# A change to a kernel

A Trainium2 kernel in raw Bass. Each change is traced through the code before it is run; then its result is given, and at the end why.

## The inputs

The reference program's inputs, by name, type and shape:

~~~text
x: float32 [6250, 256]
src: int32 [200000]
dst: int32 [200000]
edge_weight: float32 [200000]
L0_gnn_W: float32 [256, 256]
L0_mix_Wq: float32 [256, 256]
L0_mix_Wkv: float32 [512, 256]
L0_mix_Wproj: float32 [256, 256]
L0_mix_bproj: float32 [256]
L0_ffn_W_fx: float32 [256, 512]
L0_ffn_b_fx: float32 [512]
L0_ffn_W_x: float32 [256, 512]
L0_ffn_b_x: float32 [512]
L0_ffn_W_slice: float32 [64, 64]
L0_ffn_b_slice: float32 [64]
L0_ffn_W_q: float32 [64, 64]
L0_ffn_W_k: float32 [64, 64]
L0_ffn_W_v: float32 [64, 64]
L0_ffn_W_out: float32 [512, 256]
L0_ffn_b_out: float32 [256]
L0_ffn_temperature: float32 [1, 8, 1, 1]
L1_gnn_c1_w1: float32 [256, 256]
L1_gnn_c1_b1: float32 [256]
L1_gnn_c1_w2: float32 [256, 256]
L1_gnn_c1_b2: float32 [256]
L1_gnn_c1_g: float32 [256]
L1_gnn_c1_b: float32 [256]
L1_gnn_bn1_g: float32 [256]
L1_gnn_bn1_b: float32 [256]
L1_gnn_c2_w1: float32 [256, 256]
L1_gnn_c2_b1: float32 [256]
L1_gnn_c2_w2: float32 [256, 256]
L1_gnn_c2_b2: float32 [256]
L1_gnn_c2_g: float32 [256]
L1_gnn_c2_b: float32 [256]
L1_gnn_bn2_g: float32 [256]
L1_gnn_bn2_b: float32 [256]
L1_mix_wq: float32 [256, 256]
L1_mix_wk: float32 [256, 256]
L1_mix_wv: float32 [256, 256]
L1_mix_wo: float32 [256, 256]
L1_mix_bo: float32 [256]
L1_mix_ln_k_g: float32 [64]
L1_mix_ln_k_b: float32 [64]
L1_mix_ln_v_g: float32 [64]
L1_mix_ln_v_b: float32 [64]
L1_ffn_gamma: float32 [256]
L1_ffn_beta: float32 [256]
L1_ffn_Wr: float32 [256, 8]
L1_ffn_br: float32 [8]
L1_ffn_W1: float32 [8, 256, 512]
L1_ffn_b1: float32 [8, 512]
L1_ffn_W2: float32 [8, 512, 256]
L1_ffn_b2: float32 [8, 256]
~~~

## The kernel

This version passes the check below. Parts that the changes do not touch are left out, as marked.

~~~python
import concourse.bass as bass
from concourse import mybir
from contextlib import ExitStack, contextmanager
F32 = mybir.dt.float32
I32 = mybir.dt.int32
I16 = mybir.dt.int16
BF16 = mybir.dt.bfloat16
ALU = mybir.AluOpType
ACT = mybir.ActivationFunctionType
AX = mybir.AxisListType
P = 128
NODES = 6250
EDGES = 200000
C = 256
KC = C // P
TILES = -(-NODES // P)
LAST = NODES - (TILES - 1) * P
PADDED = TILES * P
# ... lines 19 to 25 stand in the diff
SUB_EDGES = 104
# ... lines 27 to 33 stand in the diff
VIRTUAL = 4 * SLOTS
DENSE_FROM = HYBRID_TRIPS * 4 * P * SUB
EPS = 1e-5
HEADS0, HD0 = 8, 32
SLICES, SH = 64, 8
HEADS1, HD1 = 4, 64
EXPERTS, HID = 8, 512
FT = HID // P
SLOT_TILES = (2 * PADDED + EXPERTS * (P - 1)) // P
# ... lines 43 to 48 left out
def start_at_two(engine, *sems):
    for s in sems:
        engine.sem_inc(s, 2)
# ... lines 52 to 55 left out
def carry(engine, k):
    engine.sem_inc(k.carried, 1)
# ... lines 58 to 138 left out
def stage(nc):
    sems = []
    with ExitStack() as ctx:
        def sem(name):
            sems.append(ctx.enter_context(nc.semaphore(name)))
            return sems[-1]
        sb = lambda name, shape, dt=F32: ctx.enter_context(nc.sbuf_tensor(name, shape, dt))
# ... lines 146 to 156 left out
def nodes(k, t, tiles=1):
    return k.sums_t[:, :, t * P:(t + tiles) * P] if isinstance(t, int) else k.sums_t[:, :, bass.ds(t * P, tiles * P)]
def setup_stage(nc, k):
    DC = CHUNKS * SUB
    E = SUB_EDGES
    with stage(nc) as (sb, pb, sem):
        dst = sb("dst", [P, GROUPS * SUB], I32)
        part = sb("part", [P, 2, GROUPS * SUB], I32)
        low = sb("low", [P, GROUPS * SUB], BF16)
        high = sb("high", [P, GROUPS * SUB], BF16)
        count_b = sb("count_b", [P, P, 16], BF16)
        low_hot = [sb(f"low_hot{u}", [P, P, 16], BF16) for u in range(2)]
# ... lines 169 to 196 left out
        s_part, s_lh, s_node, s_spans, s_turned, s_step, s_bounds, s_moved = (sem(n) for n in (
            "parts_int", "parts_ready", "nodes_ready", "spans_ready", "spans_turned", "bound_steps", "bounds_ready", "bounds_moved"))
        s_hot, s_free, s_deg, s_degs, s_r, s_half = (sem(n) for n in ("hot_ready", "hot_free", "deg_ready", "deg_copied", "root_ready", "half_ready"))
# ... lines 200 to 202 left out
        with nc.Block() as block:
            @block.sync
            def _(sp):
# ... lines 206 to 218 left out
                sp.dma_start(k.dense_code, code[0:E, :]).then_inc(s_stored, 16)
# ... lines 220 to 225 left out
            def _(pool):
# ... lines 227 to 231 left out
                for j in range(SUB):
                    nc.gpsimd.memset(offs[:, j:j + 1], float(OFFS[j])).then_inc(s_offs, 1)
# ... lines 234 to 250 left out
            def _(dve):
# ... lines 252 to 255 left out
                nc.vector.tensor_copy(low[:, :], part[:, 0, :]).then_inc(s_lh, 1)
# ... lines 257 to 276 left out
                for e, op in enumerate((ALU.min, ALU.max, ALU.max, ALU.min, ALU.min, ALU.max)):
                    valid = P if e < 3 else E
                    first = (e % 3) * P
                    nc.vector.tensor_reduce(spans_t[:, e:e + 1], turned[e // 3][0:CHUNKS, first:first + valid], AX.X, op).then_inc(s_step, 1)
# ... lines 281 to 284 left out
                nc.vector.tensor_scalar(late_t[:, 1:2], late_t[:, 0:1], float(WINDOW), None, ALU.is_ge).then_inc(s_step, 1)
                nc.vector.scalar_tensor_tensor(late_t[:, 3:4], late_t[:, 2:3], -3.0 * SLOT_W, spans_t[:, 3:4], ALU.mult, ALU.add).then_inc(s_step, 1)
                nc.vector.tensor_scalar(spans_t[:, 2:3], spans_t[:, 2:3], float(MARGIN + 1), None, ALU.add).then_inc(s_step, 1)
                dve.wait_ge(s_step, 11)
                nc.vector.tensor_scalar(bounds_i[:, 0, 0:1], spans_t[:, 0:1], float(MARGIN), None, ALU.add).then_inc(s_bounds, 1)
                nc.vector.tensor_scalar(bounds_i[:, 0, 1:2], spans_t[:, 0:1], float(MARGIN + WINDOW - OFFS[-1]), None, ALU.add).then_inc(s_bounds, 1)
                nc.vector.tensor_tensor(bounds_i[:, 0, 2:3], spans_t[:, 2:3], late_t[:, 1:2], ALU.mult).then_inc(s_bounds, 1)
                nc.vector.tensor_scalar(bounds_i[:, 1, 0:1], spans_t[:, 3:4], float(MARGIN), None, ALU.add).then_inc(s_bounds, 1)
                nc.vector.tensor_scalar(bounds_i[:, 1, 1:2], late_t[:, 3:4], float(MARGIN + SLOT_W), None, ALU.add).then_inc(s_bounds, 1)
                nc.vector.tensor_scalar(bounds_i[:, 1, 2:3], spans_t[:, 5:6], float(MARGIN + 1), None, ALU.add).then_inc(s_bounds, 1)
                dve.wait_ge(s_lh, 2)
                dve.wait_ge(s_iota, 1)
                with dve.Fori(0, TRIPS) as i:
                    for u in range(2):
# ... lines 299 to 302 left out
                        nc.vector.tensor_tensor(high_hot[u][:, :, :], count_b[:, 0:TILES, :],
                                                high[:, cols].unsqueeze(1).to_broadcast([P, TILES, 16]),
                                                ALU.is_equal).then_inc(s_hot, 1)
# ... lines 306 to 308 left out
                nc.vector.tensor_scalar(bound_f[:, :, :, 0], bound_i[:, :, :, 0], float(-MARGIN), None, ALU.add).then_inc(s_code, 1)
                nc.vector.tensor_scalar(bound_f[:, :, :, 1], bound_i[:, :, :, 1], float(SLOT_W // 2 - MARGIN), None, ALU.add).then_inc(s_code, 1)
# ... lines 311 to 317 left out
                nc.vector.tensor_scalar(inside[:, 0, :], within[:, 0, :], float(WINDOW), None, ALU.is_lt).then_inc(s_code, 1)
# ... lines 319 to 357 left out
            def _(pe):
                pe.sem_inc(s_free, 2)
# ... lines 360 to 365 left out
                with pe.Fori(0, TRIPS) as i:
                    for u in range(2):
                        pe.wait_ge(s_hot, 2 * i + u + 1)
# ... lines 369 to 374 left out
def steps_of(i, size, more=0):
    return slice(size * i + more, size * (i + 1) + more) if isinstance(i, int) else bass.ds(size * i + more, size)
class Gather:
    def __init__(self, nc, k, name, weighted, turn, sb, pb, sem):
        self.nc, self.k, self.weighted, self.turn = nc, k, weighted, turn
# ... lines 380 to 387 left out
        self.s_turn, self.s_equal, self.s_hot, self.s_total, self.s_by_node, self.s_turned, self.s_added = (sem(f"{name}_{n}") for n in (
# ... lines 389 to 397 left out
    def gather(self, pool):
        nc, k = self.nc, self.k
        with pool.Fori(0, HYBRID_TRIPS) as i:
            for b in range(2):
                pool.wait_ge(self.s_edge[b], 32 * i + 32)
                for j in range(2):
                    pool.wait_ge(self.s_free[j], 2 * i + b + 2)
                    pool.sem_inc(self.s_turn, 1)
# ... lines 406 to 410 left out
    def make_hot(self, dve, i, n):
        nc, b, j = self.nc, n // 2, n % 2
        mine = slice(SUB * j, SUB * (j + 1))
        shape = [P, SUB, WINDOW]
        hot = self.hot[:, j, :, :]
        if j == 0:
            dve.wait_ge(self.s_edge[b], 32 * i + 32)
        if not isinstance(i, int) or 4 * i + n > 0:
            dve.wait_ge(self.s_total, 4 * i + n)
        equal = nc.vector.tensor_tensor(hot, self.k.window_id[:, :].unsqueeze(1).to_broadcast(shape), self.within[b][:, mine].unsqueeze(2).to_broadcast(shape),
                                        ALU.is_equal)
        if self.weighted:
            equal.then_inc(self.s_equal, 1)
            dve.wait_ge(self.s_equal, 4 * i + n + 1)
            weight = self.edge[b][:, 2, mine].bitcast(F32).unsqueeze(2).to_broadcast(shape)
            equal = nc.vector.tensor_tensor(hot, hot, weight, ALU.mult)
        equal.then_inc(self.s_hot, 1)
    def first_node(self, dve, c):
        return dve.value_load(self.k.bounds[0:1, steps_of(3 * c, 1)], min_val=MARGIN, max_val=MARGIN + PADDED)
    def add(self, dve, i, n, count):
# ... lines 431 to 434 left out
        out = k.sums_all[:, :, bass.ds(first, WINDOW)]
        nc.vector.tensor_tensor(out, out, self.total[j][:, C:C + KC * WINDOW].rearrange("p (a n) -> p a n", a=KC), ALU.add).then_inc(self.s_added, 1)
    def copy_total(self, act, i, n):
        j = n % 2
        act.wait_ge(self.s_total, 4 * i + n + 2)
        act.sem_inc(self.s_free[j], 1)
        act.wait_ge(self.s_turned, 4 * i + n + 1)
        self.nc.scalar.activation(self.by_node[j][:, :], self.total[j][0:WINDOW, 0:C], ACT.Copy).then_inc(self.s_by_node, 1)
    def start_tensor(self, pe):
        pe.sem_inc(self.s_total, 1)
        pe.sem_inc(self.s_turned, 2)
        for j in range(2):
            pe.sem_inc(self.s_free[j], 2)
    def multiply(self, pe, i, n):
        b, j = n // 2, n % 2
        pe.wait_ge(self.s_hot, 4 * i + n + 1)
        pe.wait_ge(self.k.s_rows[j], 256 * (self.turn * HYBRID_TRIPS + i) + 128 * b + 128)
        for m in range(SUB):
            last = self.nc.tensor.matmul(self.total[j][0:WINDOW, 0:C], self.hot[:, j, m, :], self.rows[:, j, m, :], start=(m == 0), stop=(m == SUB - 1))
        last.then_inc(self.s_total, 1)
    def turn_total(self, pe, i, n):
# ... lines 456 to 458 left out
        for a in range(KC):
            last = self.nc.tensor.transpose(self.total[j][:, C + a * WINDOW:C + (a + 1) * WINDOW], self.by_node[j][:, a * P:(a + 1) * P], self.k.ident[0:WINDOW, 0:WINDOW])
        last.then_inc(self.s_turned, 1)
class Dense:
    def __init__(self, nc, k, name, weighted, s_added, sb, pb, sem):
        self.nc, self.k, self.weighted, self.s_added = nc, k, weighted, s_added
        E = SUB_EDGES
        spare = k.x[:, :, :].rearrange("p t c -> p (t c)")
        place = [0]
        def cut(n):
# ... lines 469 to 479 stand in the diff
            self.piece = [sb(f"{name}_piece{r}", [E, 4 * SUB], BF16) for r in range(3)]
# ... lines 481 to 488 stand in the diff
        sp.wait_ge(self.s_hot, 4 * s + 1)
        mine = steps_of(s, 4 * SUB)
        sp.dma_start(self.code[:, :], k.dense_code[:, mine]).then_inc(self.s_meta, 16)
        sp.dma_start(self.low[:, :], k.late_dram[1, 0:SUB_EDGES, steps_of(s, 4 * SUB, CHUNKS * SUB)]).then_inc(self.s_meta, 16)
        if self.weighted:
            sp.dma_start(self.weight[:, :].bitcast(I32), k.ins["dense_edges"][0:SUB_EDGES, 2, mine]).then_inc(self.s_meta, 16)
    def start_vector(self, dve):
        dve.sem_inc(self.s_hot, 1)
    def split_weights(self, dve, s):
        nc = self.nc
        for r in range(3):
            rest = self.weight if r == 0 else self.rest[r - 1]
            nc.vector.tensor_copy(self.piece[r][:, :], rest[:, :]).then_inc(self.s_piece, 1)
            if r < 2:
                dve.wait_ge(self.s_piece, 5 * s + 2 * r + 1)
# ... lines 504 to 525 stand in the diff
        first = dve.value_load(k.bounds[0:1, steps_of(3 * (4 * s + c + CHUNKS), 1)], min_val=MARGIN, max_val=MARGIN + PADDED)
        if c == 0:
            dve.wait_ge(self.s_turned, s + 1)
        dve.wait_ge(self.s_added, count + 1)
        out = k.sums_all[:, :, bass.ds(first, SLOTS)]
        more = self.out[:, C:C + KC * VIRTUAL].rearrange("p (a v) -> p a v", a=KC)[:, :, c * SLOTS:(c + 1) * SLOTS]
# ... lines 532 to 538 stand in the diff
    def copy_by_slot(self, act, s):
# ... lines 540 to 550 stand in the diff
            fill_bank(self.nc, self.bank[b], b, self.code_hot[u], self.heavy[u] if self.weighted else [self.low_hot[u]]).then_inc(self.s_bank, 1)
    def multiply(self, pe, s, first, last):
        if first == 0:
            pe.wait_ge(self.s_block, 12 * s + 15)
            if not isinstance(s, int) or s > 0:
                pe.wait_ge(self.s_added, 8 * s + 1)
        for t in range(first, last):
            product = self.nc.tensor.matmul(self.out[0:VIRTUAL, 0:C], self.block[:, t, :], self.k.rows[:, t, :], start=(t == 0), stop=(t == TILES - 1))
        if last == TILES:
            product.then_inc(self.s_out, 1)
    def turn(self, pe, s):
        pe.wait_ge(self.s_by_slot, s + 1)
# ... lines 563 to 566 left out
def fill_bank(nc, bank, b, code_hot, low_hots):
    subs = Dense.BANKS[b]
    for n, j in enumerate(subs):
        low, high = max(OFFS[j], b * SLOT_W), min(OFFS[j] + SLOT_W, (b + 1) * SLOT_W)
        for r, low_hot in enumerate(low_hots):
            last = nc.tensor.matmul(bank[:, (low - b * SLOT_W) * TILES:(high - b * SLOT_W) * TILES], low_hot[:, :, j],
                                    code_hot[:, j, (low - OFFS[j]) * TILES:(high - OFFS[j]) * TILES],
                                    start=(n == 0 and r == 0), stop=(n == len(subs) - 1 and r == len(low_hots) - 1), skip_group_check=True)
    return last
class Late:
    def __init__(self, nc, k, name, g, d, sem):
        self.nc, self.k, self.name, self.g, self.d = nc, k, name, g, d
        spare = k.x[:, :, :].rearrange("p t c -> p (t c)")
        place = [0]
        def cut(n):
            place[0] += n
            return spare[:, place[0] - n:place[0]]
        n = 2 * CHUNKS * SUB
        self.left, self.low, self.weight = (cut(n) for f in range(3))
        self.block = cut(TILES * SLOTS).rearrange("p (t v) -> p t v", v=SLOTS)
        self.code_hot = cut(CODES * SUB).rearrange("p (j c) -> p j c", j=SUB)
        self.low_hot = cut(P * SUB).rearrange("p (c j) -> p c j", j=SUB)
        self.by_slot = cut(C)[0:SLOTS]
        self.code = cut(SUB)
        self.s_load, self.s_v, self.s_p = (sem(f"{name}_late_{n}") for n in ("loaded", "vector", "tensor"))
    def load(self, sp):
# ... lines 593 to 596 left out
        sp.dma_start(self.low, k.late_dram[1]).then_inc(self.s_load, 16)
# ... lines 598 to 620 left out
    def vector(self, dve, added):
        nc, k, d = self.nc, self.k, self.d
        def body(w, c, values):
# ... lines 624 to 626 left out
            nc.vector.tensor_tensor(self.low_hot, k.low_id[:, :, :], self.low[:, mine].unsqueeze(1).to_broadcast([P, P, SUB]), ALU.is_equal).then_inc(self.s_v, 1)
            dve.wait_ge(self.s_v, v + 1)
            if d.weighted:
                nc.vector.tensor_tensor(self.low_hot, self.low_hot, self.weight[:, mine].unsqueeze(1).to_broadcast([P, P, SUB]), ALU.mult).then_inc(self.s_v, 1)
            else:
                dve.sem_inc(self.s_v, 1)
            nc.vector.tensor_scalar(self.left[:, mine], self.left[:, mine], float(-CODES), None, ALU.add).then_inc(self.s_v, 1)
            nc.vector.tensor_tensor(self.code_hot, k.code_id[:, :].unsqueeze(1).to_broadcast([P, SUB, CODES]), self.code.unsqueeze(2).to_broadcast([P, SUB, CODES]),
                                    ALU.is_equal).then_inc(self.s_v, 1)
# ... lines 636 to 647 left out
            dve.sem_inc(self.s_v, 1)
# ... lines 649 to 669 left out
def hybrid_stage(nc, k, name, weighted, turn, sb, pb, sem, work):
    g = Gather(nc, k, name, weighted, turn, sb, pb, sem)
    d = Dense(nc, k, name, weighted, g.s_added, sb, pb, sem)
# ... lines 673 to 681 left out
    def of_tile(tiles, n, do, *args):
        if n < len(tiles):
            do(*args, *tiles[n])
    with nc.Block() as block:
        @block.sync
        def _(sp):
            g.load_edges(sp, 0, 0)
            d.load_codes(sp, 0)
            work.load(sp, 0, 0, P)
            g.load_edges(sp, 0, 1)
            def body(i, tiles, more):
                if more:
                    d.load_codes(sp, i + 1)
                of_tile(tiles, 1, work.load, sp)
                if more:
                    g.load_edges(sp, i + 1, 0)
                if len(tiles) == 2:
                    work.load(sp, 2 * i + 2, 0, P)
                if more:
# ... lines 701 to 707 left out
        def _(dve):
            nc.vector.memset(k.sums_all[:, :, :], 0.0).then_inc(g.s_added, 1)
            d.start_vector(dve)
            g.make_hot(dve, 0, 0)
            g.make_hot(dve, 0, 1)
            for c in range(4):
                d.make_hot(dve, 0, c)
            def body(i, tiles, more):
                g.add(dve, i, 0, 8 * i)
# ... lines 717 to 722 stand in the diff
                of_tile(tiles, 0, work.vector, dve, 3)
                g.add(dve, i, 2, 8 * i + 2)
# ... lines 725 to 739 stand in the diff
        @block.scalar
        def _(act):
            for c in range(4):
                d.copy_block(act, 0, c)
            def body(i, tiles, more):
                g.copy_total(act, i, 0)
                of_tile(tiles, 0, work.scalar, act, 0)
                of_tile(tiles, 0, work.scalar, act, 1)
                g.copy_total(act, i, 1)
                of_tile(tiles, 0, work.scalar, act, 2)
                g.copy_total(act, i, 2)
                of_tile(tiles, 1, work.scalar, act, 0)
                d.copy_by_slot(act, i)
                of_tile(tiles, 0, work.scalar, act, 3)
                of_tile(tiles, 1, work.scalar, act, 1)
                if more:
                    d.copy_block(act, i + 1, 0)
                g.copy_total(act, i, 3)
                if more:
                    d.copy_block(act, i + 1, 1)
                of_tile(tiles, 1, work.scalar, act, 2)
                if more:
                    d.copy_block(act, i + 1, 2)
                    d.copy_block(act, i + 1, 3)
                of_tile(tiles, 1, work.scalar, act, 3)
            iterations(act, body)
            work.end_scalar(act)
        @block.tensor
        def _(pe):
            g.start_tensor(pe)
            d.start_tensor(pe)
            work.start_tensor(pe)
            for c in range(4):
                d.build(pe, 0, c)
            def body(i, tiles, more):
                g.multiply(pe, i, 0)
                of_tile(tiles, 0, work.tensor, pe, 0)
                d.multiply(pe, i, cuts[0], cuts[1])
                g.turn_total(pe, i, 0)
                of_tile(tiles, 0, work.tensor, pe, 1)
# ... lines 780 to 799 left out
                of_tile(tiles, 1, work.tensor, pe, 2)
                if more:
                    d.build(pe, i + 1, 2)
                of_tile(tiles, 1, work.tensor, pe, 3)
                if more:
# ... lines 805 to 809 left out
def residents(nc, k, ctx):
    sb = lambda name, shape, dt=F32: ctx.enter_context(nc.sbuf_tensor(name, shape, dt))
    k.carried = ctx.enter_context(nc.semaphore("carried_waits"))
    k.s_rows = [ctx.enter_context(nc.semaphore(f"rows_gathered{j}")) for j in range(2)]
    k.x = sb("x", [P, TILES, C])
    k.bounds = sb("bounds", [1, 6 * CHUNKS], I32)
    k.late_next = sb("late_next", [1, 2 * CHUNKS + 2], I32)
    k.window_id = sb("window_id", [P, WINDOW])
    k.low_id = sb("low_id", [P, P, SUB], BF16)
    k.code_id = sb("code_id", [P, CODES], BF16)
# ... lines 820 to 832 left out
    k.bn_scale = sb("bn_scale", [P, KC])
    k.bn_shift = sb("bn_shift", [P, KC])
    k.gate = sb("gate", [P, TILES, 2])
    k.slot = sb("slot", [P, TILES, 2], I32)
    k.expert_of = sb("expert_of", [P, SLOT_TILES], I32)
    k.s_scattered = ctx.enter_context(nc.semaphore("rows_scattered"))
    k.s_returned = [ctx.enter_context(nc.semaphore(f"rows_returned{u}")) for u in range(2)]
    k.s_stored = [ctx.enter_context(nc.semaphore(f"expert_rows_stored{u}")) for u in range(2)]
# ... lines 841 to 848 stand in the diff
    k.soft = wide[:, 0:TILES * 2 * C].rearrange("p (t c) -> p t c", c=2 * C)
def row_stats(nc, k, t):
    return nc.vector.bn_stats(at(k.raw, t), at(k.x, t))
def row_moments(nc, dve, k, s_step):
    done = [0]
    def step(instruction):
        instruction.then_inc(s_step, 1)
        done[0] += 1
# ... lines 857 to 883 left out
def keys_stage(nc, k):
    with stage(nc) as (sb, pb, sem):
# ... lines 886 to 903 left out
        s_xn, s_turned, s_xt, s_row, s_kv, s_neg, s_exp, s_val, s_key, s_sum = (sem(f"ky_{n}") for n in (
            "rows_ready", "rows_turned", "turned_copied", "table_row", "kv_ready", "negative_ready",
            "exp_ready", "value_copied", "key_ready", "context_added"))
        with nc.Block() as block:
            @block.sync
            def _(sp):
# ... lines 910 to 912 left out
                for u in range(2):
                    sp.sem_inc(s_kept[u], 16)
# ... lines 915 to 966 left out
            def _(pe):
# ... lines 968 to 996 left out
                pe.sem_inc(s_done, 1)
# ... lines 998 to 1001 left out
class Attention0:
    def __init__(self, nc, k, sb, pb, sem):
        self.nc, self.k = nc, k
        spare = k.slices[:, :, :].rearrange("p q c -> p (q c)")
# ... lines 1006 to 1024 left out
        (self.s_turned, self.s_t, self.s_q, self.s_neg, self.s_exp, self.s_phi, self.s_prod, self.s_den_sum, self.s_max, self.s_den, self.s_qn,
         self.s_qt, self.s_qnt, self.s_out, self.s_x, self.s_bias) = (sem(f"at_{n}") for n in (
# ... lines 1027 to 1035 left out
    def start_tensor(self, pe):
        for s in (self.s_turned, self.s_t, self.s_q, self.s_phi, self.s_qt, self.s_qnt, self.s_out, self.s_x):
            pe.sem_inc(s, 1)
        for s in self.s_stored:
            pe.sem_inc(s, 16)
# ... lines 1041 to 1046 left out
    def scalar(self, act, step, t, u, rows):
# ... lines 1048 to 1055 left out
        if step == 2:
            act.wait_ge(self.s_qt, t + 2)
            act.wait_ge(self.s_out, t + 1)
# ... lines 1059 to 1065 left out
    def vector(self, dve, step, t, u, rows):
# ... lines 1067 to 1085 left out
        if step == 3:
            dve.wait_ge(self.s_x_in[u], 8 * (t - u) + 16)
            dve.wait_ge(self.s_out, t + 2)
# ... lines 1089 to 1091 left out
    def tensor(self, pe, step, t, u, rows):
# ... lines 1093 to 1111 left out
        if step == 3:
# ... lines 1113 to 1116 left out
            last.then_inc(self.s_out, 1)
# ... lines 1118 to 1120 left out
def first_update_stage(nc, k):
    PART = 7
    with stage(nc) as (sb, pb, sem):
# ... lines 1124 to 1128 left out
        s_agg, s_out, s_x, s_stats, s_step, s_rstd = (
            sem(f"fu_{n}") for n in ("sums_copied", "out_ready", "x_updated", "stats_ready", "moment_steps", "rstd"))
        with nc.Block() as block:
# ... lines 1132 to 1168 left out
            def _(pe):
                start_at_two(pe, s_out)
                pe.wait_ge(s_w, 16)
                def head(t, u, i):
# ... lines 1173 to 1176 left out
                    last.then_inc(s_out, 1)
# ... lines 1178 to 1229 left out
def slices_stage(nc, k, token, logits):
    with stage(nc) as (sb, pb, sem):
# ... lines 1232 to 1240 left out
        s_one, s_xn, s_turned, s_xt, s_lg, s_biased, s_top, s_off, s_exp, s_sum, s_inv, s_soft, s_kept, s_tok, s_xk = (sem(f"sw_{n}") for n in (
            "ones_set", "rows_ready", "rows_turned", "turned_copied", "logits_ready", "bias_added", "maximum_ready", "maximum_subtracted",
            "exp_ready", "exp_summed", "sum_inverted", "softmax_ready", "softmax_kept", "tokens_added", "rows_copied"))
        by_head = lambda ap: ap.rearrange("p (h g) -> p h g", h=SH)
        wide = lambda ap: ap.unsqueeze(2).to_broadcast([P, SH, SLICES])
        with nc.Block() as block:
# ... lines 1247 to 1256 left out
            def _(dve):
# ... lines 1258 to 1264 left out
                def logits_less_maximum(t, u):
# ... lines 1266 to 1272 left out
                    nc.vector.tensor_tensor(by_head(logit[u][:, :]), by_head(logit[u][:, :]), wide(top[u][:, :]), ALU.subtract).then_inc(s_off, 1)
                def tail(t, u, rows):
# ... lines 1275 to 1281 left out
                    nc.vector.tensor_tensor(by_head(soft[u][:, :]), by_head(exp[u][:, :]), wide(den[u][:, 1, :]), ALU.mult).then_inc(s_soft, 1)
# ... lines 1283 to 1442 left out
def second_update_stage(nc, k):
    with stage(nc) as (sb, pb, sem):
# ... lines 1445 to 1450 left out
        s_soft, s_turned, s_copied, s_out, s_add, s_x, s_stats, s_step, s_rstd = (sem(f"su_{n}") for n in (
            "softmax_copied", "softmax_turned", "turned_copied", "out_ready", "out_added", "x_updated", "stats_ready", "moment_steps", "rstd"))
        with nc.Block() as block:
# ... lines 1454 to 1496 left out
            def _(pe):
# ... lines 1498 to 1504 left out
                def tail(t, u, rows):
# ... lines 1506 to 1509 left out
                    last.then_inc(s_out, 1)
                pipelined(pe, head, tail)
class Keys1:
# ... lines 1513 to 1525 left out
        self.s_turned, self.s_t, self.s_ps, self.s_bn, self.s_mv, self.s_eps, self.s_mid, self.s_root, self.s_rs, self.s_kv, self.s_sum = (sem(f"la_{n}") for n in (
            "row_turned", "turned_copied", "kv_products", "bn_ready", "variance_ready", "eps_added", "mean_subtracted", "root_ready",
            "scale_ready", "kv_ready", "product_added"))
# ... lines 1529 to 1536 left out
    def start_tensor(self, pe):
        for s in (self.s_turned, self.s_t, self.s_ps, self.s_mid, self.s_sum):
            pe.sem_inc(s, 1)
# ... lines 1540 to 1553 left out
    def vector(self, dve, step, t, u, rows):
        nc, kv, kv_ps, bn, mv, rs = self.nc, self.kv, self.kv_ps, self.bn, self.mv, self.rs
        by_head = lambda ap: ap.rearrange("p (h d) -> p h d", d=HD1)
        over = lambda ap: ap.unsqueeze(2).to_broadcast([P, 8, HD1])
        if step == 1:
            dve.wait_ge(self.s_ps, t + 2)
            for h in range(8):
                last = nc.vector.bn_stats(bn[:, h, :], kv_ps[:, HD1 * h:HD1 * (h + 1)])
            last.then_inc(self.s_bn, 1)
            dve.wait_ge(self.s_bn, t + 1)
            carry(dve, self.k)
            for h in range(8):
                last = nc.vector.bn_aggr(mv[:, h, :], bn[:, h, :])
            last.then_inc(self.s_mv, 1)
            dve.wait_ge(self.s_mv, t + 1)
# ... lines 1569 to 1575 stand in the diff
            dve.wait_ge(self.s_mid, t + 2)
            nc.vector.tensor_tensor(by_head(kv[:, :]), by_head(kv[:, :]), over(rs[:, 2, :]), ALU.mult).then_inc(self.s_kv, 1)
    def tensor(self, pe, step, t, u, rows):
        nc, k, kv, product = self.nc, self.k, self.kv, self.product
        if step == 0:
            pe.wait_ge(self.s_rows[u], 8 * (t - u) + 16)
            pe.wait_ge(self.s_mid, t + 1)
            for a in range(KC):
# ... lines 1584 to 1604 left out
def table1_stage(nc, k):
    with stage(nc) as (sb, pb, sem):
# ... lines 1607 to 1616 left out
        s_xn, s_turned, s_xt, s_h, s_pre, s_row = (sem(f"ta_{n}") for n in (
            "rows_ready", "rows_turned", "turned_copied", "products_ready", "bias_added", "table_row"))
        with nc.Block() as block:
            @block.sync
            def _(sp):
                sp.dma_start(w[:, :, :], k.ins["L1_gnn_c1_w1"].rearrange("(k p) n -> p k n", p=P)).then_inc(s_w, 16)
                sp.dma_start(b1[:, :], k.ins["L1_gnn_c1_b1"].partition_broadcast(P)).then_inc(s_w, 16)
                for u in range(2):
                    sp.sem_inc(s_kept[u], 16)
# ... lines 1626 to 1677 left out
def attention_matrix(nc, k, product, banks):
    spare = k.x[:, :, :].rearrange("p t c -> p (t c)")
    place = [0]
    def cut(n):
        place[0] += n
        return spare[:, place[0] - n:place[0]]
# ... lines 1684 to 1782 left out
def convolve_stage(nc, k, name, w2_in, b2_in, gamma1, beta1, gamma2, beta2, scale, shift, last=False):
    CHUNK = 448
    CHUNKS = PADDED // CHUNK
    SHORT = NODES - (CHUNKS - 1) * CHUNK
    chunk = lambda c: k.sums_t[:, :, c * CHUNK:(c + 1) * CHUNK] if isinstance(c, int) else k.sums_t[:, :, bass.ds(c * CHUNK, CHUNK)]
    with stage(nc) as (sb, pb, sem):
# ... lines 1789 to 1795 left out
        s_out, s_h, s_stats = (sem(f"{name}_{n}") for n in ("out_ready", "h_ready", "stats_ready"))
        with nc.Block() as block:
# ... lines 1798 to 1827 left out
            def _(pe):
                start_at_two(pe, s_out)
                pe.wait_ge(s_w, 32)
                def head(c, u, i):
# ... lines 1832 to 1835 left out
                    last.then_inc(s_out, 1)
# ... lines 1837 to 1854 left out
def table2_stage(nc, k, scale, shift):
    with stage(nc) as (sb, pb, sem):
# ... lines 1857 to 1862 left out
        s_w, s_h, s_out, s_pre, s_row = (sem(f"tb_{n}") for n in ("weights_loaded", "h_ready", "out_ready", "bias_added", "table_row"))
        with nc.Block() as block:
# ... lines 1865 to 1894 left out
            def _(pe):
                start_at_two(pe, s_out)
                pe.wait_ge(s_w, 32)
                def head(t, u, i):
# ... lines 1899 to 1902 left out
                    last.then_inc(s_out, 1)
                pipelined(pe, head, no_tail)
class Mix1:
    def __init__(self, nc, k, sb, pb, sem):
# ... lines 1907 to 1911 left out
        bank, spare = pb("as_bank"), pb("as_spare")
# ... lines 1913 to 1917 left out
        self.s_turned, self.s_t, self.s_out, self.s_x, self.s_bias = (sem(f"as_{n}") for n in (
# ... lines 1919 to 1924 left out
    def start_tensor(self, pe):
        for s in (self.s_turned, self.s_t, self.s_out, self.s_x):
            pe.sem_inc(s, 1)
        for s in self.s_stored:
            pe.sem_inc(s, 16)
# ... lines 1930 to 1935 left out
    def scalar(self, act, step, t, u, rows):
        nc = self.nc
        if step == 0:
            act.wait_ge(self.s_turned, t + 2)
            act.wait_ge(self.s_out, t + 1)
# ... lines 1941 to 1947 left out
    def vector(self, dve, step, t, u, rows):
        nc = self.nc
        if step == 1:
            dve.wait_ge(self.s_x_in[u], 8 * (t - u) + 16)
            dve.wait_ge(self.s_out, t + 2)
# ... lines 1953 to 1956 left out
    def tensor(self, pe, step, t, u, rows):
# ... lines 1958 to 1964 left out
        if step == 1:
# ... lines 1966 to 1969 left out
            last.then_inc(self.s_out, 1)
# ... lines 1971 to 1978 left out
        s_h, s_turned, s_res, s_relu, s_stats, s_step, s_rstd = (sem(f"tu_{n}") for n in (
            "h_ready", "turned", "residual_added", "relu_added", "stats_ready", "moment_steps", "rstd"))
# ... lines 1981 to 2022 left out
def router_stage(nc, k):
    E = EXPERTS
    with stage(nc) as (sb, pb, sem):
# ... lines 2026 to 2036 left out
        s_z, s_zg, s_xn, s_turned, s_xt, s_kept, s_lg, s_logit = (sem(f"ro_{n}") for n in (
            "z_ready", "scaled", "rows_ready", "rows_turned", "turned_copied", "turned_kept", "logits_ready", "bias_added"))
        with nc.Block() as block:
# ... lines 2040 to 2053 left out
            def _(dve):
# ... lines 2055 to 2066 left out
                def tail(t, u, rows):
                    ready(dve, s_lg, t)
                    nc.vector.tensor_tensor(at(logit, t), logits[u][:, 0:E], br[:, :], ALU.add).then_inc(s_logit, 1)
# ... lines 2070 to 2096 left out
def place_rows(nc, k, logit):
    E = EXPERTS
    wide3 = [P, TILES, E]
    with stage(nc) as (sb, pb, sem):
# ... lines 2101 to 2105 left out
        before = sb("pl_before", [P, P])
# ... lines 2107 to 2114 left out
        with nc.Block() as block:
            @block.vector
            def _(dve):
# ... lines 2118 to 2159 left out
                step(nc.vector.tensor_tensor(pos[:, :, :], pos[:, :, :], earlier[:, 0:TILES * E].rearrange("p (t e) -> p t e", e=E), ALU.add))
                step(nc.vector.tensor_tensor(pos[:, :, :], pos[:, :, :], base[:, 1, :].unsqueeze(1).to_broadcast(wide3), ALU.add))
                for r in range(2):
                    step(nc.vector.tensor_scalar(mask[:, :, :], rank[:, :, :], float(r), None, ALU.is_equal))
# ... lines 2164 to 2171 left out
                for e in range(1, E):
# ... lines 2173 to 2179 left out
            def _(pool):
                nc.gpsimd.memset(before[:, :], 0.0).then_inc(s_c, 1)
# ... lines 2182 to 2184 left out
                nc.gpsimd.affine_select(out=before[:, :], in_=before[:, :], compare_op=ALU.is_ge, fill=1.0, base=0,
                                        pattern=[[-1, P]], channel_multiplier=1).then_inc(s_c, 1)
            @block.tensor
            def _(pe):
                pe.wait_ge(s_m, 1)
                pe.wait_ge(s_c, 3)
                for bank, weights in ((earlier, before), (in_tile, k.ones)):
                    nc.tensor.matmul(bank[:, 0:TILES * E], weights[:, :], mask[:, :, :].rearrange("p t e -> p (t e)"),
                                     start=True, stop=True).then_inc(s_p, 1)
def experts_stage(nc, k):
    with stage(nc) as (sb, pb, sem):
        place = [0]
        def cut(n):
            place[0] += n
            return k.wide[:, place[0] - n:place[0]]
        w1 = cut(EXPERTS * KC * HID).rearrange("p (e k n) -> p e k n", e=EXPERTS, k=KC)
        b1 = cut(EXPERTS * HID).rearrange("p (e n) -> p e n", e=EXPERTS)
# ... lines 2202 to 2208 stand in the diff
def scatter_stage(nc, k, w1, w2, b1, s_w):
    with nc.Block() as block:
        @block.sync
        def _(sp):
            for e in range(EXPERTS):
                sp.dma_start(w1[:, e], k.ins["L1_ffn_W1"][e].rearrange("(k p) n -> p k n", p=P)).then_inc(s_w, 16)
                sp.dma_start(b1[:, e], k.ins["L1_ffn_b1"][e].partition_broadcast(P)).then_inc(s_w, 16)
                sp.dma_start(w2[:, e], k.ins["L1_ffn_W2"][e].rearrange("(k p) n -> p k n", p=P)).then_inc(s_w, 16)
# ... lines 2217 to 2223 left out
def multiply_stage(nc, k, cut, w1, w2, b1, b2, s_w):
    with stage(nc) as (sb, pb, sem):
        rows = [cut(C) for u in range(2)]
        rows_t = [cut(C).rearrange("p (a n) -> p a n", a=KC) for u in range(2)]
        pre = [cut(HID) for u in range(2)]
        hid = [cut(HID) for u in range(2)]
        hid_t = [cut(HID).rearrange("p (f n) -> p f n", f=FT) for u in range(2)]
        y = [cut(C) for u in range(2)]
# ... lines 2232 to 2237 left out
        s_turned, s_rows_t, s_up, s_pre, s_hid, s_ht, s_hid_t, s_down, s_y, s_done = (sem(f"ex_{n}") for n in (
            "rows_turned", "turned_copied", "up_ready", "bias_added", "hidden_ready", "hidden_turned", "hidden_copied", "down_ready", "y_ready", "y_stored"))
# ... lines 2240 to 2243 left out
        with nc.Block() as block:
# ... lines 2245 to 2253 left out
            def _(pool):
                start_at_two(pool, s_done)
                with pool.Fori(0, SLOT_TILES // 2) as i:
                    for u in range(2):
# ... lines 2258 to 2261 left out
                        pool.sem_inc(s_done, 1)
# ... lines 2263 to 2331 left out
def return_stage(nc, k):
    ROUND = 7
    ROUNDS = TILES // ROUND
    with stage(nc) as (sb, pb, sem):
# ... lines 2336 to 2341 left out
        s_out = [sem(f"rt_stored{u}") for u in range(2)]
# ... lines 2343 to 2350 left out
        with nc.Block() as block:
# ... lines 2352 to 2365 left out
            def _(act):
                act.sem_inc(s_both, 2 * ROUND)
# ... lines 2368 to 2372 left out
            def _(dve):
                def add(r, u, i):
# ... lines 2375 to 2378 left out
                    dve.wait_ge(s_out[u], 16 * i + 16)
# ... lines 2380 to 2391 left out
            def _(sp):
                for u in range(2):
                    sp.sem_inc(s_out[u], 16)
                def store(r, u, i):
                    sp.wait_ge(s_both, ROUND * r + 3 * ROUND)
                    if isinstance(r, int):
                        first, whole = r * ROUND * P, (TILES - 1) * P
                        sp.dma_start(k.out[first:whole, :].rearrange("(t p) c -> p t c", p=P), both[u][:, 0:ROUND - 1, :]).then_inc(s_out[u], 16)
                        sp.dma_start(k.out[whole:NODES, :], both[u][0:LAST, ROUND - 1, :]).then_inc(s_out[u], 16)
                    else:
                        sp.dma_start(k.out[bass.ds(r * ROUND * P, ROUND * P), :].rearrange("(t p) c -> p t c", p=P), both[u][:, :, :]).then_inc(s_out[u], 16)
                rounds(sp, store)
                sp.wait_ge(s_out[0], 16 + 16 * (ROUNDS // 2 + 2))
                sp.wait_ge(s_out[1], 16 + 16 * (ROUNDS // 2))
# ... lines 2406 to 2412 left out
def gps_two_layers(nc, ins, out):
# ... lines 2414 to 2426 left out
    with ExitStack() as ctx:
        residents(nc, k, ctx)
        setup_stage(nc, k)
        wide_residents(nc, k, ctx)
# ... lines 2431 to 2434 left out
        with ExitStack() as ffn:
            k.w_slice = ffn.enter_context(nc.sbuf_tensor("w_slice", [P, KC, 2 * C], F32))
            k.b_slice = ffn.enter_context(nc.sbuf_tensor("b_slice", [P, 2 * C], F32))
# ... lines 2438 to 2449 left out
def kernel(**inputs):
    import numpy as np
    import concourse.bacc as bacc
    from concourse.bass_utils import run_bass_kernel_spmd as run
    i = {n: np.asarray(a) for n, a in inputs.items()}
    def by_column(a, fill):
        flat = np.full(GROUPS * SUB * P, fill, a.dtype)
        flat[:EDGES] = a
        return flat.reshape(GROUPS * SUB, P)
    def twice(w):
        m = np.zeros((P, P), w.dtype)
        m[:64, :64] = w
        m[64:, 64:] = w
        return m
    def blocks(n):
        return np.kron(np.eye(P // n, dtype=np.float32), np.ones((n, n), np.float32))
    src, dst, weight = (by_column(a, f) for a, f in ((i["src"], 0), (i["dst"], PADDED - 1), (i["edge_weight"], 0)))
# ... lines 2467 to 2476 stand in the diff
    x = np.zeros((PADDED, C), i["x"].dtype)
    x[:NODES] = i["x"]
    channels = lambda a: a.reshape(KC, P).T
    arrays = {
        "x_in": x, "edges": edges.transpose(0, 3, 1, 2), "dst_cols": dst.T, "gather_edges": gather, "dense_edges": dense, "blocks32": blocks(32), "blocks64": blocks(64),
        "L0_mix_WqT": i["L0_mix_Wq"].T, "L0_mix_WkvT": i["L0_mix_Wkv"].T, "L0_mix_WprojT": i["L0_mix_Wproj"].T,
        "L0_ffn_W_xT": i["L0_ffn_W_x"].T, "L0_ffn_b_x4": i["L0_ffn_b_x"].reshape(4, P).T, "pair_slice": twice(i["L0_ffn_W_slice"]),
        "b_slice8": np.tile(i["L0_ffn_b_slice"], SH), "pair_qkv": np.stack([twice(i["L0_ffn_W_" + n]) for n in "qkv"]),
        "temperature": i["L0_ffn_temperature"].reshape(-1),
        "bn_rows": np.stack([channels(i["L1_gnn_" + n]) for n in ("c1_b2", "c1_g", "c1_b", "bn1_g", "bn1_b", "c2_b2", "c2_g", "c2_b", "bn2_g", "bn2_b")]),
        "L1_mix_wkvT": np.concatenate([i["L1_mix_wk"].T, i["L1_mix_wv"].T], 1), "L1_mix_woT": i["L1_mix_wo"].T,
        "key_g2": np.tile(i["L1_mix_ln_k_g"], 2), "key_b2": np.tile(i["L1_mix_ln_k_b"], 2),
        "val_gb2": np.stack([np.tile(i["L1_mix_ln_v_g"], 2), np.tile(i["L1_mix_ln_v_b"], 2)], 1),
    }
    arrays = {n: np.ascontiguousarray(arrays.get(n, i.get(n))) for n in _INS}
    nc = bacc.Bacc("TRN2", target_bir_lowering=False, num_devices=1)
    ins = {n: nc.dram_tensor(f"in_{n}", a.shape, mybir.dt.from_np(a.dtype), kind="ExternalInput").ap() for n, a in arrays.items()}
    out = nc.dram_tensor("out", (NODES, C), F32, kind="ExternalOutput").ap()
# ... lines 2495 to 2497 left out
~~~

## The check

Each version is built for the chip and then run in the instruction-level simulator with its race detector on. The run must end, and the outputs must be finite and agree with the reference within bounds. A version can fail by a data race, a semaphore race, a deadlock, NaN or inf, wrong values, a read of memory that it has not written, or a refusal by the build. The simulator fills memory that was never written with NaN and refuses most reads of bytes that still belong to an earlier tile.

## Change 1, to the kernel above

~~~diff
--- before.py
+++ after.py
@@ -19,7 +19,7 @@
 SUB = 8
 TRIPS = -(-EDGES // (P * SUB * 4))
 GROUPS = 4 * TRIPS
-WINDOW = 64
+WINDOW = 32
 MARGIN = 32
 HYBRID_TRIPS = 27
 SUPERS = 27
@@ -27,7 +27,7 @@
 CHUNKS = 4 * SUPERS
 SLOT_W = 10
 SLOTS = 3 * SLOT_W
-OFFS = (0, 0, 3, 6, 10, 13, 17, 20)
+OFFS = (0, 0, 1, 5, 10, 11, 15, 20)
 CODES = SLOT_W * TILES
 CENTRE = CODES // 2
 NO_CODE = CENTRE + 5
@@ -469,11 +469,13 @@
             place[0] += n
             return spare[:, place[0] - n:place[0]]
         self.block = cut(TILES * VIRTUAL).rearrange("p (t v) -> p t v", v=VIRTUAL)
-        self.code_hot = [cut(CODES * SUB // 2).bitcast(BF16).rearrange("p (j c) -> p j c", j=SUB)[0:E] for u in range(2)]
-        self.low_hot = [cut(P * SUB // 2).bitcast(BF16).rearrange("p (c j) -> p c j", j=SUB)[0:E] for u in range(2)]
+        self.uses, self.before = ((0, 1, 0, 1), (-2, -1, 0, 1)) if weighted else ((0, 1, 2, 0), (-1, -3, -2, 0))
+        self.code_hot = [cut(CODES * SUB // 2).bitcast(BF16).rearrange("p (j c) -> p j c", j=SUB)[0:E] for u in range(max(self.uses) + 1)]
         self.by_slot = cut(C)[0:VIRTUAL]
+        self.low_hot = [sb(f"{name}_low_hot{u}", [E, P, SUB], BF16) for u in range(1 if weighted else 3)]
         self.code = sb(f"{name}_code", [E, 4 * SUB])
         self.low = sb(f"{name}_low", [E, 4 * SUB])
+        self.low_b = sb(f"{name}_low_b", [E, 4 * SUB], BF16)
         self.weight = sb(f"{name}_weight", [E, 4 * SUB]) if weighted else None
         if weighted:
             self.rest = [sb(f"{name}_rest{r}", [E, 4 * SUB]) for r in range(2)]
@@ -481,8 +483,9 @@
             self.heavy = [[sb(f"{name}_heavy{u}{r}", [E, P, SUB], BF16) for r in range(3)] for u in range(2)]
         self.bank = [pb(f"{name}_bank{b}") for b in range(3)]
         self.out = pb(f"{name}_dense")
-        self.s_meta, self.s_low, self.s_piece, self.s_hot, self.s_bank, self.s_block, self.s_out, self.s_by_slot, self.s_turned = (sem(f"{name}_{n}") for n in (
-            "codes_loaded", "low_ready", "pieces_ready", "dense_hot", "bank_built", "block_copied", "dense_out", "by_slot_copied", "by_slot_turned"))
+        self.s_meta, self.s_low_b, self.s_low, self.s_piece, self.s_hot, self.s_bank, self.s_block, self.s_out, self.s_by_slot, self.s_turned = (sem(f"{name}_{n}") for n in (
+            "codes_loaded", "low_rounded", "low_ready", "pieces_ready", "dense_hot", "bank_built", "block_copied", "dense_out", "by_slot_copied", "by_slot_turned"))
+    FIRST_BANK = 9
     META = 3
     def load_codes(self, sp, s):
         k = self.k
@@ -504,22 +507,25 @@
                 nc.vector.tensor_tensor(self.rest[r][:, :], rest[:, :], self.piece[r][:, :], ALU.subtract).then_inc(self.s_piece, 1)
                 dve.wait_ge(self.s_piece, 5 * s + 2 * r + 2)
     def make_hot(self, dve, s, c):
-        nc, u, E = self.nc, c % 2, SUB_EDGES
+        nc, u, E = self.nc, self.uses[c], SUB_EDGES
         if c == 0:
             dve.wait_ge(self.s_meta, 16 * (3 if self.weighted else 2) * (s + 1))
+            nc.vector.tensor_copy(self.low_b[:, :], self.low[:, :]).then_inc(self.s_low_b, 1)
+            dve.wait_ge(self.s_low_b, s + 1)
             if self.weighted:
                 self.split_weights(dve, s)
-        dve.wait_ge(self.s_bank, 12 * s + 3 * c + 1)
+        dve.wait_ge(self.s_bank, 12 * s + 3 * self.before[c] + 3 + self.FIRST_BANK)
+        low_hot = self.low_hot[0 if self.weighted else u]
         mine = slice(c * SUB, (c + 1) * SUB)
         over = lambda buf: buf[:, mine].unsqueeze(1).to_broadcast([E, P, SUB])
-        nc.vector.tensor_tensor(self.low_hot[u], self.k.low_id[0:E], over(self.low), ALU.is_equal).then_inc(self.s_low, 1)
+        nc.vector.tensor_tensor(low_hot[:, :, :], self.k.low_id[0:E], over(self.low_b), ALU.is_equal).then_inc(self.s_low, 1)
         for j in range(SUB):
             last = nc.vector.tensor_scalar(self.code_hot[u][:, j, :], self.k.code_id[0:E, :], self.code[:, c * SUB + j:c * SUB + j + 1], None, ALU.is_equal)
         if self.weighted:
             dve.wait_ge(self.s_low, 4 * s + c + 1)
             dve.wait_ge(self.s_piece, 5 * s + 5)
             for r in range(3):
-                last = nc.vector.tensor_tensor(self.heavy[u][r][:, :, :], self.low_hot[u], over(self.piece[r]), ALU.mult)
+                last = nc.vector.tensor_tensor(self.heavy[u][r][:, :, :], low_hot[:, :, :], over(self.piece[r]), ALU.mult)
         last.then_inc(self.s_hot, 1)
     def add(self, dve, s, c, count):
         k = self.k
@@ -532,7 +538,7 @@
         self.nc.vector.tensor_tensor(out, out, more, ALU.add).then_inc(self.s_added, 1)
     def copy_block(self, act, s, c):
         for b in range(3):
-            act.wait_ge(self.s_bank, 12 * s + 3 * c + b + 5)
+            act.wait_ge(self.s_bank, 12 * s + 3 * c + b + 1 + self.FIRST_BANK)
             first = c * SLOTS + b * SLOT_W
             self.nc.scalar.activation(self.block[:, :, first:first + SLOT_W], self.bank[b][:, 0:CODES].rearrange("p (v t) -> p t v", t=TILES),
                                       ACT.Copy).then_inc(self.s_block, 1)
@@ -540,11 +546,11 @@
         act.wait_ge(self.s_out, s + 1)
         self.nc.scalar.activation(self.by_slot, self.out[0:VIRTUAL, 0:C], ACT.Copy).then_inc(self.s_by_slot, 1)
     def start_tensor(self, pe):
-        pe.sem_inc(self.s_bank, 4)
+        pe.sem_inc(self.s_bank, self.FIRST_BANK)
         pe.sem_inc(self.s_block, 3)
     BANKS = ((0, 1, 2, 3), (4, 2, 3, 5, 6), (7, 5, 6))
     def build(self, pe, s, c):
-        u = c % 2
+        u = self.uses[c]
         pe.wait_ge(self.s_hot, 4 * s + c + 2)
         for b in range(3):
             pe.wait_ge(self.s_block, 12 * s + 3 * c + b + 1)
@@ -717,6 +723,7 @@
                 g.make_hot(dve, i, 2)
                 of_tile(tiles, 0, work.vector, dve, 1)
                 g.add(dve, i, 1, 8 * i + 1)
+                of_tile(tiles, 0, work.vector, dve, 2)
                 g.make_hot(dve, i, 3)
                 if more:
                     d.make_hot(dve, i + 1, 0)
@@ -725,15 +732,19 @@
                 if more:
                     g.make_hot(dve, i + 1, 0)
                     d.make_hot(dve, i + 1, 1)
+                    if not weighted:
+                        d.make_hot(dve, i + 1, 2)
                 of_tile(tiles, 1, work.vector, dve, 1)
+                if more:
+                    d.make_hot(dve, i + 1, 2 if weighted else 3)
+                of_tile(tiles, 1, work.vector, dve, 2)
                 for c in range(4):
                     d.add(dve, i, c, 8 * i + 3 + c)
-                if more:
-                    d.make_hot(dve, i + 1, 2)
                 g.add(dve, i, 3, 8 * i + 7)
                 if more:
                     g.make_hot(dve, i + 1, 1)
-                    d.make_hot(dve, i + 1, 3)
+                    if weighted:
+                        d.make_hot(dve, i + 1, 3)
                 of_tile(tiles, 1, work.vector, dve, 3)
             iterations(dve, body)
             late.vector(dve, 8 * SUPERS)
@@ -841,8 +852,8 @@
     k.mix1 = k.mix0
     k.s_back = [ctx.enter_context(nc.semaphore(f"rows_back{r}")) for r in range(TILES // BACK)]
 def wide_residents(nc, k, ctx):
-    k.wide = wide = ctx.enter_context(nc.sbuf_tensor("wide", [P, TILES * 2 * C + KC * (MARGIN + WINDOW)], F32))
-    n = KC * (MARGIN + PADDED + WINDOW)
+    k.wide = wide = ctx.enter_context(nc.sbuf_tensor("wide", [P, TILES * 2 * C + KC * (MARGIN + 64)], F32))
+    n = KC * (MARGIN + PADDED + 64)
     k.sums_all = wide[:, 0:n].rearrange("p (a n) -> p a n", a=KC)
     k.sums_t = k.sums_all[:, :, MARGIN:]
     k.rows = wide[:, n:n + TILES * C].rearrange("p (t c) -> p t c", c=C)
@@ -1569,7 +1580,7 @@
             nc.vector.tensor_scalar(rs[:, 0, :], mv[:, :, 1], EPS, None, ALU.add).then_inc(self.s_eps, 1)
             dve.wait_ge(self.s_sum, t + 1)
             nc.vector.tensor_tensor(by_head(kv[:, :]), by_head(kv_ps[:, :]), over(mv[:, :, 0]), ALU.subtract).then_inc(self.s_mid, 1)
-        if step == 3:
+        if step == 2:
             dve.wait_ge(self.s_root, t + 1)
             nc.vector.reciprocal(rs[:, 2, :], rs[:, 1, :]).then_inc(self.s_rs, 1)
             dve.wait_ge(self.s_rs, t + 1)
@@ -2202,7 +2213,7 @@
         w2 = sb("ex_w2", [P, EXPERTS, FT, C])
         s_w = sem("ex_weights_loaded")
         scatter_stage(nc, k, w1, w2, b1, s_w)
-        place[0] = KC * (MARGIN + PADDED + WINDOW)
+        place[0] = KC * (MARGIN + PADDED + 64)
         b2 = cut(EXPERTS * C).rearrange("p (e n) -> p e n", e=EXPERTS)
         multiply_stage(nc, k, cut, w1, w2, b1, b2, s_w)
         return_stage(nc, k)
@@ -2467,10 +2478,11 @@
     edges = np.stack([a.view(np.int32).reshape(2 * TRIPS, 16, P) for a in (src, dst, weight)], 1)[:2 * HYBRID_TRIPS]
     gather = np.stack([a.view(np.int32)[:CHUNKS * SUB].T for a in (src, dst, weight)], 1)
     dense = np.zeros((P, 3, CHUNKS * SUB), np.int32)
-    dense[:, 1, :] = NODES
+    spare = NODES + np.arange(CHUNKS * SUB * SUB_EDGES - EDGES + DENSE_FROM, dtype=np.int32) // 32
     dense[SUB_EDGES:, 1, :] = 1 << 20
     for f, a in enumerate((i["src"], i["dst"], i["edge_weight"])):
         a = np.ascontiguousarray(a[DENSE_FROM:]).view(np.int32)
+        a = np.concatenate([a, spare if f == 1 else 0 * spare])
         flat = dense[:SUB_EDGES, f, :].T.reshape(-1)
         flat[:len(a)] = a
         dense[:SUB_EDGES, f, :] = flat.reshape(CHUNKS * SUB, SUB_EDGES).T
~~~

### Trace

1. Hunks, in diff order.
 - `WINDOW` 64→32: `hot`, `window_id`, `by_node`, the two transposes in `total`, the late bounds.
 - `OFFS`: the slot ranges used by `fill_bank`.
 - Dense init: `uses`, `before`, up to three `code_hot`; `low_hot` leaves the cut of `k.x` for its own SBUF (one buffer weighted, three otherwise); new `low_b`, `s_low_b`, `FIRST_BANK = 9`.
 - `make_hot`, `copy_block`, `start_tensor`, `build`: new buffer indices and `s_bank` counts.
 - Vector body: new `work.vector` step 2 calls, earlier dense `make_hot` calls.
 - `wide_residents` and `place[0]`: literal 64. Keys1: step 3 → 2.
 - Host: padding edges of `dense_edges`.

2. `WINDOW`. `total[j][0:WINDOW, 0:C]` is now [32,256]. The transposes take columns 256..288 and 288..320, inside the 512 fp32 of one bank. Each reads `by_node[j][:, a*P:(a+1)*P]`, [32,128], against `ident[0:32,0:32]`, so each output is [128,32]. The rearrange in `g.add` covers C..C+64. `wide` keeps its size through the literal 64: a first node of at most `MARGIN + PADDED` plus 32 or `SLOTS`=30 columns ends within MARGIN+PADDED+64. In the late bounds, `MARGIN + WINDOW - OFFS[-1]` = 44 is positive, and `inside` uses the same `WINDOW`. Nodes past the window remain late work.

3. `OFFS` = 0,0,1,5,10,11,15,20, width 10. Bank 0 (slots 0..10): j=0 and 1 full, j=2 1..10, j=3 5..10. Bank 1: j=4 full, j=2 10..11, j=3 10..15, j=5 11..20, j=6 15..20. Bank 2: j=7 full, j=5 20..21, j=6 20..25. `BANKS` lists exactly these, and each list's first entry spans the full bank, so `start` covers every column later accumulated. 490 columns fit a 512-column bank.

4. Space in `k.x`: 49*256 = 12544 words. Unweighted: block 49*120 = 5880, three `code_hot` of 1960 = 5880, `by_slot` 256; total 12016, which fits. Weighted: 5880+3920+256 = 10056. New SBUF: an unweighted stage gains 3*2048+64 bytes and loses 2048 of `hot`, if that has its two-buffer shape; the weighted stage gains about as much as it loses. The full total cannot be formed from the printed lines.

5. Does Late, which cuts the same `k.x`, now overlap something live? Late places three 1728 = 5184, block to 6654, `code_hot` to 10574, `low_hot` to 11598, `by_slot` to 11854, code to 11862. Unweighted Dense `by_slot` is now 11760..12016, so Late's `code` newly overlaps it. The last reader of Dense `by_slot` is the tensor `turn` of super 26. `late.vector(dve, 8 * SUPERS)` follows `d.add`, whose c==0 call waits `s_turned` at `s + 1`, so vector writes there follow that read.

6. `s_bank` counts. It starts at 9, and build (s,c) ends at 9+12s+3(c+1). `make_hot` waits 12s+3*before+12, meaning build (s,before) has finished.
 - Weighted (-2,-1,0,1): s=0 waits 6, 9, 12, 15. Buffers 0,1,0,1 are each reused two chunks later, and the wait names exactly that earlier build.
 - Unweighted uses (0,1,2,0), before (-1,-3,-2,0): chunk 0 follows chunk 3 of s-1 on buffer 0; chunk 1 follows chunk 1 of s-1 (-3); chunk 2 follows chunk 2 (-2); chunk 3 follows chunk 0. At s=0 the waits are 9, 3, 6, 12. Middle s=13: 165, 159, 162, 168, where build (12,3) gives 9+144+12 = 165. Last s=26: 321, 315, 318, 324; build (25,3) gives 321 and build (26,0) gives 324.
 - `copy_block` waits 12s+3c+b+10: the b-th fill of that chunk. The tensor engine is the only printed incrementer.

7. Weighted `low_hot` is one buffer. Written at chunk c+1 while heavy(c) reads it? In the prologue chunk 1's `s_bank` wait of 9 is already met, so no semaphore lies between heavy(0)'s third product and the next `is_equal`. Both are vector instructions. The PSUM page gives that queue strict order, and the Vector page says the next op does not start until the previous pipe empties; its warning concerns a read after a write, not a write after a read. The reader has consumed its last input by then, so the bytes are safe. The detector's handling of this pair is not printed, a residual doubt. The dangerous direction, `low_hot` into heavy, has `dve.wait_ge(self.s_low, 4 * s + c + 1)`.

8. `low_b`. Written by `tensor_copy`, then `dve.wait_ge(self.s_low_b, s + 1)` before the first `is_equal`. Rewriting at s+1 comes after `s_meta`, whose DMA waits `s_hot` at 4(s+1)+1, every hot of super s. That also protects `low` and the pieces. Compared values are ids below 128, exact in bf16. The unweighted tensor engine reads `low_hot[u]` with `u = self.uses[c]` on both sides.

9. Deadlock in the new vector order? Unweighted trip i: dense hots 0, 1, 2 of i+1, vector(1,1), hot 3, vector(1,2), then `d.add`. Hot 3 needs build (i+1,0); weighted hot 2 needs the same build. That build needs hot 0, issued earlier, and banks freed by copies of (i,3) in an earlier trip. Its place in the tensor order is in left-out lines, but it comes before `d.build(pe, i + 1, 2)`, and nothing printed makes it wait on `d.add(i)`. `d.multiply(i+1)`, which does, is in the next trip.

10. Keys1 step 2 waits `s_root` at t+1. The root's scalar step is left out. If at step 2 or earlier, for tile 0 it follows `copy_total(i, 1)`, which needs only hots 0 and 1, so vector step 2 before `g.make_hot(dve, i, 3)` is safe. For tile 1, `scalar` step 2 follows `copy_block(i+1, 1)`, needing dense hot 1, issued already. Scalar step 3 would be a risk for tile 0, as it follows `copy_by_slot`; no printed line puts the root there.

11. Data order in Keys1: `s_mid` t+2 comes from step 1 of the same tile, and the multiply still increments `s_kv`. The next step 1 overwrites `kv` after `s_sum` t+1. `rs[:, 2, :]` is read after `s_rs`. The other work classes' printed `vector` branches test steps 1 and 3; step 2 does nothing there on printed lines.

12. Host. Capacity 108*8*104 = 89856; edges from 110592 leave 89408, so `spare` has 448 entries, nodes 6250..6263, below 6272. The concatenated length equals `flat` exactly. Padding rows carry src 0 and weight 0 and land only in padded nodes. Rows past 104 keep 1<<20.

13. No fault is certain. The riskiest new access is the unweighted reuse of `code_hot[0]` by chunks 0 and 3, closed by `dve.wait_ge(self.s_bank, 12 * s + 3 * self.before[c] + 3 + self.FIRST_BANK)`. Remaining doubts are the weighted `low_hot` rewrite in step 7 and the unseen order in steps 9 and 10. A pass is forecast.

Verdict before the run: it passes the check (chance of passing: 71 in 100).

### Result

The version failed with a data race.

~~~text
RaceCondition: Single-core race (core 0)
WRITE(e1_low_hot0) without proper synchronization with prior op READ(e1_low_hot0) which is DVE instruction #3926, but this WRITE is only synchronized with DVE instructions through #3915.
Prior Instruction I-5717 : DVE TensorTensor out=[dt.bfloat16@e1_heavy02_set:[[1024, 104], [1, 1024]]] in=[dt.bfloat16@e1_low_hot0_set:[[1024, 104], [1, 1024]], dt.bfloat16@e1_piece2_set:[[32, 104], [0, 128], [1, 8]]] op=AluOpType.mult  update:S[e1_dense_hot]++1
Current Instruction I-5719 : DVE TensorTensor wait:S[e1_bank_built]>=9 out=[dt.bfloat16@e1_low_hot0_set:[[1024, 104], [1, 1024]]] in=[dt.bfloat16@low_id_set:[[1024, 104], [1, 1024]], dt.bfloat16@e1_low_b_set+8:[[32, 104], [0, 128], [1, 8]]] op=AluOpType.is_equal  update:S[e1_low_ready]++1
~~~

## Trying a fix

The write `I-5719`, the `is_equal` into `e1_low_hot0` for chunk 1 (`e1_low_b_set+8`), is not ordered after the read `I-5717`, DVE #3926, chunk 0's third product into `e1_heavy02`. Its wait `S[e1_bank_built]>=9` is `12 * s + 3 * self.before[c] + 3 + self.FIRST_BANK` at s=0, c=1, which the starting 9 already meets. Eight `tensor_scalar` and three products precede #3926 inclusive, so #3915 is chunk 0's `is_equal`, covered by the `s_low` wait. The change's single weighted `low_hot` set this off, and step 7 wrongly cleared it on queue order. A repair that keeps the single buffer must make each rewrite follow the previous chunk's products, by a wait or an explicit drain. Their last one raises `s_hot` to 4*s+c+1, so one wait in `make_hot` serves every chunk and keeps the single buffer. `low_b` and the pieces are already covered through `s_meta`.

~~~diff
--- before.py
+++ after.py
@@ -517,4 +517,6 @@
         dve.wait_ge(self.s_bank, 12 * s + 3 * self.before[c] + 3 + self.FIRST_BANK)
         low_hot = self.low_hot[0 if self.weighted else u]
+        if self.weighted:
+            dve.wait_ge(self.s_hot, 4 * s + c + 1)
         mine = slice(c * SUB, (c + 1) * SUB)
         over = lambda buf: buf[:, mine].unsqueeze(1).to_broadcast([E, P, SUB])
~~~

`s_hot` starts at 1 and rises once per chunk, so the count is met by the previous chunk's last product and, at s=0, c=0, by `start_vector`. Every awaited increment precedes the wait on the vector queue, so no deadlock or semaphore race is added, and no space is used. What remains is a fault hidden behind this one, mostly Keys1's step 2 against left-out scalar and tensor lines; a pass is likelier. Chance of passing: 82 in 100.

The patched version passed the check.

The run confirms that the `s_hot` wait cures the race for the single weighted `low_hot`, and that no second fault lay behind it in this check; the patched version was not run on a chip. It gives up any overlap of a chunk's `is_equal` with the previous chunk's products. At c=0 the wait adds nothing, since `s_meta` already orders that rewrite in later supers. The same line serves chunks 2 and 3; no run tested these alone.

## Why change 1 failed

The rule comes from the message: for this check, issue order on DVE does not order a write after a read; a wait that covers the read, directly or through another engine, or an explicit drain must come between. Before the change two buffers did this: chunk 2's count, 12·0 + 3·2 + 1 = 7 = 4 + 3, named build (0,0), which had waited for chunk 0's hot. Whether a chip is harmed is unclear: the Vector page measures stale reads after writes, and says an op not held starts earlier.

The trace in hindsight. Step 7 went wrong. It found the exact pair and saw that the wait of 9 was already met, then closed it with "The reader has consumed its last input by then". That assumed the next op always waits for an empty pipe. The cited Vector page adds that the gap is not a data-visibility fence and that an op not held starts earlier. Nor did it settle whether the check accepts queue order. The removed `self.low_hot[u]` showed what the old waits protected: `before` (-2,-1,0,1) names the build two chunks back, which suits two buffers and not one.

Step 5 is incomplete: unweighted Dense `by_slot` at 11760..12016 also overlaps Late `by_slot` at 11598..11854, not only `code`. In step 7's pattern, the rewrite of the single `low_hot` from chunk 1 to chunk 2 lacked a covering printed wait too, since `s_bank` 12 reaches only as far as chunk 0's products. The patched version's `s_hot` wait covers it.

To carry over. When a change merges two alternating buffers into one, recompute which earlier use each remaining wait covers. An overwrite on the same Vector queue needs a wait that covers the last read, or an explicit drain, before it; issue order did not satisfy this check.
